# A change to a kernel

A Trainium2 kernel in raw Bass. Each change is traced through the code before it is run; then its result is given, and at the end why.

## The inputs

The reference program's inputs, by name, type and shape:

~~~text
L0_attn_a_x: float32 [32, 256, 128]
L0_attn_a_Wq: float32 [128, 128]
L0_attn_a_Wk: float32 [128, 128]
L0_attn_a_Wq2: float32 [128, 128]
L0_attn_a_Wk2: float32 [128, 128]
L0_attn_a_Wv: float32 [128, 128]
L0_attn_a_Wproj: float32 [128, 128]
L0_attn_b_W_charge: float32 [1, 128]
L0_attn_b_b_charge: float32 [1]
L0_attn_b_W_shell: float32 [64, 128]
L0_attn_b_b_shell: float32 [64]
L0_attn_b_omega: float32 [32, 64]
L0_attn_b_rff_bias: float32 [32]
L0_attn_b_W_combine: float32 [64, 320]
L0_attn_b_W_v: float32 [128, 128]
L0_attn_b_b_v: float32 [128]
L0_attn_b_W_out: float32 [128, 128]
L0_attn_b_b_out: float32 [128]
L0_attn_b_log_temp: float32 []
L0_ffn_centroids: float32 [8, 128]
L0_ffn_ln_g: float32 [128]
L0_ffn_ln_b: float32 [128]
L0_ffn_w1: float32 [8, 128, 512]
L0_ffn_b1: float32 [8, 512]
L0_ffn_w2: float32 [8, 512, 128]
L0_ffn_b2: float32 [8, 128]
~~~

## The kernel

This version passes the check below. Parts that the changes do not touch are left out, as marked.

~~~python
import math
from contextlib import ExitStack
import concourse.bass as bass
from concourse import mybir
F32 = mybir.dt.float32
BF16 = mybir.dt.bfloat16
I32 = mybir.dt.int32
U32 = mybir.dt.uint32
ALU = mybir.AluOpType
ACT = mybir.ActivationFunctionType
AX = mybir.AxisListType
P = 128
D = 128
B, T = 32, 256
TOKENS = B * T
TILES = TOKENS // P
PER = T // P
H = 16
DH = D // H
E = 8
CAP = TOKENS // E
F = 512
FC = F // P
SLOTS = CAP // P
# ... lines 25 to 28 left out
GROUP = 4
PASSES = 8
CANDS = 15
TAKEN = -1.5e38
ROUND = 1.5 * 2.0**23
TWO_PI = (6.28125, 0.0019350051879882812, 3.0199159819567e-07)
PI = 3.1415925
ROOM = 1
def wait_apart(eng, semaphore, value, passed):
    eng.wait_ge(semaphore, value)
    eng.sem_inc(passed, 1)
class Chain:
    def __init__(self, eng, sem):
        self.eng, self.sem, self.n = eng, sem, 0
# ... lines 43 to 48 left out
    def sem(name):
        used.append(nc.alloc_semaphore(name))
        return used[-1]
# ... lines 52 to 66 left out
        norm_rows = nc.dram_tensor("norm_rows", (TOKENS, D), F32, kind="Internal").ap()
        ffn_rows = nc.dram_tensor("ffn_rows", (TOKENS, D), F32, kind="Internal").ap()
# ... lines 69 to 99 left out
def statistics(nc, sem, k, tag, twice=False):
    with ExitStack() as ctx:
        def sb(name, shape, dt=F32):
            return ctx.enter_context(nc.sbuf_tensor(f"{name}_{tag}", shape, dt))
# ... lines 104 to 145 left out
        def sb(name, shape, dt=F32):
            return ctx.enter_context(nc.sbuf_tensor(f"{name}_aa", shape, dt))
        def ps(name):
            return ctx.enter_context(nc.psum_tensor(f"{name}_aa", [P, 512], F32))
# ... lines 150 to 188 left out
        passed = sem("aa_passed")
# ... lines 190 to 214 left out
                def turn(g, par, i, more):
                    if more:
                        queries(g + 1, 1 - par)
# ... lines 218 to 232 left out
                def turn(g, par, i, more):
                    for h in range(H):
                        wait_apart(pool, patt_done, H * g + h + 1, passed)
                        diag = patt[h % 4][:, :].rearrange("p (c q) -> p c q", q=P)[:, 0:3:2, :]
                        pool.affine_select(out=diag, in_=diag, pattern=[[0, 2], [1, P]], compare_op=ALU.is_ge,
                                           fill=0.0, base=0, channel_multiplier=-1).then_inc(masked, 1)
                        if more and h == 8:
                            keys(g + 1, 1 - par)
                        if more and h == 12:
                            queries(g + 1, 1 - par, (spread[par], 256 * i + 256))
# ... lines 243 to 390 left out
def normalise_for_experts(nc, sem, d, k, norm_rows, layer):
# ... lines 392 to 394 left out
    with ExitStack() as ctx:
        def sb(name, shape, dt=F32):
            return ctx.enter_context(nc.sbuf_tensor(f"{name}_{tag}", shape, dt))
        def ps(name):
            return ctx.enter_context(nc.psum_tensor(f"{name}_{tag}", [P, 512], F32))
        k = {**k, "rstd_1": sb("rstd_1", [P, TILES]), "rstd_2": sb("rstd_2", [P, TILES]), "shift_2": sb("shift_2", [P, TILES])}
        statistics(nc, sem, k, tag, twice=True)
        gain = sb("gain", [P, D])
        bias = sb("bias", [P, D])
# ... lines 404 to 408 left out
        p_t = [ps(f"p_t{i}") for i in range(2)]
# ... lines 410 to 420 left out
        rows = norm_rows.rearrange("(n p) d -> p n d", p=P)
# ... lines 422 to 425 left out
        with nc.Block() as block:
            @block.sync
            def _(sp):
# ... lines 429 to 434 left out
                sp.dma_start(bias[:], d["L0_ffn_ln_b"].rearrange("(a d) -> a d", a=1).broadcast_to([P, D])).then_inc(loaded, 16)
                sp.dma_start(cent[:], d["centroids_t"]).then_inc(loaded, 16)
                def turn(g, b, i):
                    sp.wait_ge(norm_done, g + 3)
                    sp.dma_start(rows[:, bass.ds(GROUP * g, GROUP), :], norm[b][:]).then_inc(stored[b], 16)
                plan(sp, turn)
                for counter in stored:
                    sp.wait_ge(counter, ROOM + 16 * (steps // NB))
            @block.vector
            def _(dve):
                dve.wait_ge(loaded, 48)
                def turn(g, b, i):
                    dve.wait_ge(gained_done, g + 1)
                    for j in range(GROUP):
                        n = GROUP * g + j
                        dve.tensor_scalar(raw[b % 2][:, j, :], k["x"][:, n, :], k["rstd_2"][:, bass.ds(n, 1)],
                                          k["shift_2"][:, bass.ds(n, 1)], ALU.mult, ALU.add).then_inc(raw_done, 1)
                    dve.wait_ge(raw_done, GROUP * g + GROUP)
                    dve.wait_ge(norm_done, g + 1)
                    dve.tensor_tensor(gained[b % 2][:], raw[b % 2][:], gain[:, None, :].broadcast_to([P, GROUP, D]),
                                      ALU.mult).then_inc(gained_done, 1)
                plan(dve, turn)
                dve.wait_ge(scored, steps + 2)
                dve.tensor_copy(k["scores"][:, :, :], p_sc[:, :].rearrange("p (n e) -> p e n", e=E)).then_inc(kept, 1)
            @block.gpsimd
            def _(pool):
                pool.wait_ge(loaded, 48)
                def turn(g, b, i):
                    pool.wait_ge(gained_done, g + 3)
                    pool.wait_ge(stored[b], ROOM + 16 * i)
                    pool.wait_ge(turned, g + 1)
                    pool.tensor_tensor(norm[b][:], gained[b % 2][:], bias[:, None, :].broadcast_to([P, GROUP, D]),
                                       ALU.add).then_inc(norm_done, 1)
                plan(pool, turn)
            @block.tensor
            def _(pe):
                pe.wait_ge(loaded, 48)
                def turn(g, b, i):
                    pe.wait_ge(norm_done, g + 3)
                    pe.wait_ge(copied, g + 1)
                    for j in range(GROUP):
                        mm = pe.transpose(p_t[b % 2][:, j * P:(j + 1) * P], norm[b][:, j, :], k["ident"][:])
                    mm.then_inc(turned, 1)
                    pe.wait_ge(copied, g + 3)
                    for j in range(GROUP):
                        mm = pe.matmul(p_sc[:, bass.ds((GROUP * g + j) * E, E)], norm_t[b % 2][:, j, :], cent[:],
                                       start=True, stop=True)
                    mm.then_inc(scored, 1)
                plan(pe, turn)
            @block.scalar
            def _(act):
                def turn(g, b, i):
                    act.wait_ge(raw_done, GROUP * g + GROUP)
                    for j in range(GROUP):
                        n = GROUP * g + j
                        act.activation(k["x"][:, n, :], k["x"][:, n, :], ACT.Identity, bias=k["shift"][:, bass.ds(n, 1)],
                                       scale=k["rstd_1"][:, bass.ds(n, 1)]).then_inc(x_done, 1)
                    act.wait_ge(turned, g + NB + 1)
                    act.wait_ge(scored, g + 1)
                    act.activation(norm_t[b % 2][:], p_t[b % 2][:, :].rearrange("p (j q) -> p j q", j=GROUP),
                                   ACT.Identity).then_inc(copied, 1)
# ... lines 496 to 501 stand in the diff
        def ps(name):
            return ctx.enter_context(nc.psum_tensor(f"{name}_{tag}", [P, 512], F32))
        first_cand = sb("first_cand", [P, CANDS])
        digits = sb("digits", [P, PASSES, CANDS], U32)
        weight = sb("weight", [P, PASSES])
        before = sb("before", [P, P], BF16)
        ones = sb("ones", [P, P], BF16)
        lanes = sb("lanes", [P, P], BF16)
        place = sb("place", [P, TILES, 2, SLOTS], BF16)
        eighth = sb("eighth", [P, 2, SLOTS], BF16)
        ones_f = sb("ones_f", [P, TILES])
        avail = sb("avail", [P, TILES])
        s = sb("s", [P, TILES])
        cand = sb("cand", [P, CANDS], U32)
# ... lines 516 to 539 stand in the diff
        w1 = [sb(f"w1_{i}", [P, F]) for i in range(2)]
        w2 = [sb(f"w2_{i}", [P, FC, D]) for i in range(2)]
        b1 = [sb(f"b1_{i}", [P, FC]) for i in range(2)]
        b2 = [sb(f"b2_{i}", [P, D]) for i in range(2)]
        rows = [sb(f"rows{i}", [P, SLOTS, D]) for i in range(2)]
        rows_t = sb("rows_t", [P, CAP])
        hid = sb("hid", [P, FC, CAP])
# ... lines 547 to 566 stand in the diff
        rt_done = sem(f"rows_turned_{tag}")
        rt_copied = sem(f"rows_t_copied_{tag}")
        up_done = sem(f"up_done_{tag}")
        gelu_done = sem(f"gelu_done_{tag}")
        down_done = sem(f"down_done_{tag}")
        y_copied = sem(f"y_copied_{tag}")
        y_ready = sem(f"y_ready_{tag}")
        scattered = [sem(f"scattered{i}_{tag}") for i in range(2)]
# ... lines 575 to 605 stand in the diff
                    sp.dma_start(b2[par][:], b2_src).then_inc(wl[par], 16)
                plan(sp, turn)
            @block.vector
            def _(dve):
                dve.wait_ge(consts, 16 * 7)
                dve.memset(ones[:], 1.0).then_inc(sv, 1)
# ... lines 612 to 775 stand in the diff
                    for m in range(8):
                        gelu(m)
                    copy_y(0)
                    copy_y(1)
# ... lines 780 to 808 stand in the diff
    per = TILES // steps
    with ExitStack() as ctx:
        buf = [ctx.enter_context(nc.sbuf_tensor(f"buf{i}_{tag}", [P, per, D], F32)) for i in range(4)]
        loaded = [sem(f"rows_loaded{i}_{tag}") for i in range(4)]
        added = sem(f"rows_added_{tag}")
        measured = sem(f"rows_measured_{tag}")
        stored = sem(f"out_stored_{tag}")
        rows = rows_dram.rearrange("(n p) d -> p n d", p=P)
        out_v = out.rearrange("b (t p) d -> p (b t) d", p=P) if out is not None else None
        with nc.Block() as block:
            @block.sync
            def _(sp):
                for g in range(steps):
                    if g >= 4:
                        sp.wait_ge(added, g - 3)
                    sp.dma_start(buf[g % 4][:], rows[:, g * per:(g + 1) * per, :]).then_inc(loaded[g % 4], 16)
            if out is not None:
                @block.scalar
                def _(act):
                    for g in range(steps):
                        act.wait_ge(added, g + 1)
                        act.dma_start(out_v[:, g * per:(g + 1) * per, :], k["x"][:, g * per:(g + 1) * per, :]).then_inc(stored, 16)
                    act.wait_ge(stored, 16 * steps)
            @block.vector
            def _(dve):
                for g in range(steps):
                    dve.wait_ge(loaded[g % 4], 16 * (g // 4) + 16)
                    part = k["x"][:, g * per:(g + 1) * per, :]
                    dve.tensor_tensor(part, part, buf[g % 4][:], ALU.add).then_inc(added, 1)
                    if out is None:
                        dve.wait_ge(added, g + 1)
                        for n in range(g * per, (g + 1) * per):
# ... lines 841 to 851 left out
def features(nc, d, k, sem, values, phases, powers, decay):
    W = FEAT + D
    steps = TILES // GROUP
    with ExitStack() as ctx:
        def sb(name, shape, dt=F32):
            return ctx.enter_context(nc.sbuf_tensor(f"{name}_fe", shape, dt))
        def ps(name):
            return ctx.enter_context(nc.psum_tensor(f"{name}_fe", [P, 512], F32))
# ... lines 860 to 878 left out
        p_t = [ps(f"p_t{i}") for i in range(2)]
# ... lines 880 to 1004 left out
def attend(nc, d, k, sem, values, phases, powers, decay):
    KC = 3
    with ExitStack() as ctx:
        def sb(name, shape, dt=F32):
            return ctx.enter_context(nc.sbuf_tensor(f"{name}_at", shape, dt))
        def ps(name):
            return ctx.enter_context(nc.psum_tensor(f"{name}_at", [P, 512], F32))
# ... lines 1012 to 1033 left out
        p_y = ps("p_y")
# ... lines 1035 to 1054 left out
        passed = sem("at_passed")
# ... lines 1056 to 1060 left out
        with nc.Block() as block:
# ... lines 1062 to 1090 left out
            def _(pe):
# ... lines 1092 to 1094 left out
                def turn(g, par):
# ... lines 1096 to 1115 left out
                    for c in range(3):
                        mm = pe.transpose(p_pt[:, c * P:(c + 1) * P], prob[par][:, c * P:(c + 1) * P], k["ident"][:])
# ... lines 1118 to 1125 left out
                    for t in range(PER):
                        mm = pe.matmul(p_y[:, t * D:(t + 1) * D], o_t[par][:, t * P:(t + 1) * P], w_out[:], start=True, stop=True)
# ... lines 1128 to 1147 left out
            def _(dve):
                def turn(g, par):
# ... lines 1150 to 1152 left out
                    dve.tensor_tensor_reduce(logit[par][:, P:384], p_s[par][:, P:384], decay[:], 1.0, -3.0e38,
                                             ALU.mult, ALU.max, top[par][:, 1:2]).then_inc(l_done, 1)
                    dve.wait_ge(l_done, ROOM + 2 * g + 2)
                    dve.tensor_scalar(ntop[par][:], top[par][:], -1.0, None, ALU.mult).then_inc(n_done, 1)
# ... lines 1157 to 1163 left out
                    for t in range(PER):
                        tile = bass.ds(PER * g + t, 1)
                        xs = k["x"][:, tile, :].rearrange("p a e -> p (a e)")
                        dve.scalar_tensor_tensor(xs, p_y[:, t * D:(t + 1) * D], rmass[par][:, t:t + 1], xs,
                                                 ALU.mult, ALU.add).then_inc(x_done, 1)
                    for t in range(PER):
                        dve.wait_ge(x_done, ROOM + 2 * g + t + 1)
                        tile = bass.ds(PER * g + t, 1)
# ... lines 1172 to 1174 left out
def _layouts(i):
    import numpy as np
    def rope_pair(w):
        t = np.asarray(w).T
        half = np.arange(D).reshape(H, 2, DH // 2)[:, ::-1, :].reshape(D)
        return np.stack([t, t[:, half]], 0)
# ... lines 1181 to 1199 left out
def _constants():
    import numpy as np
    bfloat16 = mybir.dt.np(BF16)
    c = {"c_ident": np.eye(P, dtype=np.float32)}
    inv = 1.0 / 10000.0 ** (np.arange(0, DH, 2, dtype=np.float32) / np.float32(DH))
    freqs = np.outer(np.arange(T, dtype=np.float32), inv.astype(np.float32)).astype(np.float32)
    cos, sin = np.cos(freqs).astype(np.float32).T, np.sin(freqs).astype(np.float32).T
    c["c_rope"] = np.stack([np.tile(np.concatenate([cos, cos]), (H, 1)),
                            np.tile(np.concatenate([sin, -sin]), (H, 1))], 1)
    keys = (np.arange(1, CANDS + 1, dtype=np.uint64) << 28).astype(np.uint32)
    bits = np.where(keys >> 31, keys ^ np.uint32(1 << 31), ~keys)
    c["c_first_cand"] = np.tile(bits.view(np.float32), (P, 1))
    shifts = 28 - 4 * np.arange(PASSES)
    dig = np.stack([(np.arange(1, CANDS + 1, dtype=np.uint64) << int(s)).astype(np.uint32) for s in shifts])
# ... lines 1214 to 1220 stand in the diff
    place[:, :, 1, :] = p[:, None, None]
    c["c_place"] = place.astype(bfloat16)
    c["c_eighth"] = np.tile(np.arange(SLOTS).astype(bfloat16), (P, 2, 1))
    q, m = np.arange(P)[:, None], np.arange(T)[None, :]
    c["c_decay"] = np.exp(np.float32(-0.3) * np.abs(q + P - m).astype(np.float32) / np.float32(10.0)).astype(np.float32)
    c["c_bar"] = np.where(p[:, None] < p[None, :], -1e30, 0.0).astype(bfloat16)
    c["c_ident_b"] = np.eye(P).astype(bfloat16)
    scale = math.sqrt(2.0 / (2 * RFF)) * math.sqrt(math.exp(-0.5))
# ... lines 1229 to 1249 left out
~~~

## The check

Each version is built for the chip and then run in the instruction-level simulator with its race detector on. The run must end, and the outputs must be finite and agree with the reference within bounds. A version can fail by a data race, a semaphore race, a deadlock, NaN or inf, wrong values, a read of memory that it has not written, or a refusal by the build. The simulator fills memory that was never written with NaN and refuses most reads of bytes that still belong to an earlier tile.

## Change 1, to the kernel above

~~~diff
--- before.py
+++ after.py
@@ -496,6 +496,8 @@
                 plan(act, turn)
 def experts(nc, sem, d, k, norm_rows, ffn_rows, layer):
     tag = f"e{layer}"
+    CHUNKS = 8
+    per = TILES // CHUNKS
     with ExitStack() as ctx:
         def sb(name, shape, dt=F32):
             return ctx.enter_context(nc.sbuf_tensor(f"{name}_{tag}", shape, dt))
@@ -516,24 +518,27 @@
         reach = sb("reach", [P, TILES, CANDS], BF16)
         count = sb("count", [P, CANDS])
         passed = sb("passed", [P, CANDS])
-        found_f = sb("found_f", [P, 1])
         found = sb("found", [P, 1], U32)
         prefix = sb("prefix", [P, 1], U32)
         flip = sb("flip", [P, 1], U32)
         above = sb("above", [P, TILES], BF16)
         equal = sb("equal", [P, TILES], BF16)
         total = sb("total", [P, TILES])
+        sure = sb("sure", [P, 1])
         need = sb("need", [P, 1])
         rank = sb("rank", [P, TILES])
         within = sb("within", [P, TILES])
-        chosen = sb("chosen", [P, TILES], BF16)
+        chosen = [sb(f"chosen{i}", [P, TILES], BF16) for i in range(2)]
+        upto = sb("upto", [P, TILES])
+        order = sb("order", [P, TILES])
         slot = sb("slot", [P, TILES])
         slot_i = sb("slot_i", [P, TILES], I32)
         low = sb("low", [P, TILES], I32)
         high = sb("high", [P, TILES], I32)
-        low_f = sb("low_f", [P, TILES])
-        high_f = sb("high_f", [P, TILES])
+        low_b = sb("low_b", [P, TILES], BF16)
+        high_b = sb("high_b", [P, TILES], BF16)
         lane_of = sb("lane_of", [P, TILES, P], BF16)
+        tile_is = sb("tile_is", [P, TILES, 2 * SLOTS], BF16)
         tile_of = sb("tile_of", [P, TILES, 2, SLOTS], BF16)
         tok_hi = sb("tok_hi", [P, SLOTS])
         index = [sb(f"index{i}", [P, SLOTS], U32) for i in range(2)]
@@ -547,20 +552,26 @@
         y = sb("y", [P, SLOTS, D])
         yb = [sb(f"yb{i}", [P, SLOTS, D]) for i in range(2)]
         p_cnt = ps("p_cnt")
-        p_pre = ps("p_pre")
-        p_tot = ps("p_tot")
-        p_idx = ps("p_idx")
+        p_rank = ps("p_rank")
+        p_list = ps("p_list")
         p_t = ps("p_t")
         p_h = [ps(f"p_h{i}") for i in range(2)]
-        p_y = ps("p_y")
+        p_y = [ps(f"p_y{i}") for i in range(2)]
+        p_idx = p_list[:, 2 * TILES:2 * TILES + 2 * SLOTS]
         consts = sem(f"consts_{tag}")
         wl = [sem(f"expert_loaded{i}_{tag}") for i in range(2)]
         reached = sem(f"reached_{tag}")
         counted = sem(f"counted_{tag}")
         sv = sem(f"search_step_{tag}")
+        lv = sem(f"list_step_{tag}")
+        prefixed = sem(f"prefixed_{tag}")
         marked = sem(f"marked_{tag}")
         ranked = sem(f"ranked_{tag}")
-        onehot = sem(f"onehot_{tag}")
+        chosen_done = sem(f"chosen_{tag}")
+        chosen_ranked = sem(f"chosen_ranked_{tag}")
+        slots_done = sem(f"slots_done_{tag}")
+        lanes_done = sem(f"lanes_done_{tag}")
+        tiles_done = sem(f"tiles_done_{tag}")
         listed = sem(f"listed_{tag}")
         index_done = sem(f"index_done_{tag}")
         gathered = [sem(f"gathered{i}_{tag}") for i in range(2)]
@@ -575,31 +586,38 @@
         scatters_seen = sem(f"scatters_seen_{tag}")
         wait_passed = sem(f"passed_{tag}")
         def plan(eng, turn):
-            turn(0, 0, 0, search=True, compute=False)
-            with eng.Fori(0, (E - 2) // 2) as i:
-                turn(2 * i + 1, 1, i, search=True, compute=True)
-                turn(2 * i + 2, 0, i + 1, search=True, compute=True)
-            turn(E - 1, 1, E // 2 - 1, search=False, compute=True)
-            turn(E, 0, E // 2, search=None, compute=True)
-        LINKS = 1 + 6 * PASSES + 2 - 1 + 1 + 6 + 14
+            for e in range(3):
+                turn(e, e % 2, e // 2)
+            with eng.Fori(0, (E - 4) // 2) as i:
+                turn(2 * i + 3, 1, i + 1)
+                turn(2 * i + 4, 0, i + 2)
+            for e in range(E - 1, E + 2):
+                turn(e, e % 2, e // 2)
+        def does(e):
+            if not isinstance(e, int):
+                return True, (e - 1,), True
+            lists = () if e == 0 or e > E - 1 else (e - 1,) if e < E - 1 else (e - 1, e)
+            return e < E - 1, lists, e >= 2
+        MARK_LINKS = 1 + 4 * PASSES + 3 + 1
+        SEARCH_LINKS = MARK_LINKS + 6
+        PREFIXES = PASSES - 2
+        LIST_LINKS = 8
         with nc.Block() as block:
             @block.sync
             def _(sp):
-                for counter in (y_ready, scatters_seen, rt_copied, y_copied, up_done, down_done, rt_done):
-                    sp.sem_inc(counter, ROOM)
                 for dst, src in ((first_cand, "c_first_cand"), (digits, "c_digits"), (weight, "c_weight"),
                                  (before, "c_before"), (lanes, "c_lanes"), (place, "c_place"), (eighth, "c_eighth")):
                     sp.dma_start(dst[:], d[src]).then_inc(consts, 16)
-                def turn(e, par, i, search, compute):
-                    if search is None:
+                def turn(e, par, half):
+                    if isinstance(e, int) and e >= E:
                         return
                     at = bass.ds(e, 1) if not isinstance(e, int) else slice(e, e + 1)
                     w1_src = d["L0_ffn_w1"][at, :, :].rearrange("a p f -> (a p) f")
                     w2_src = d["L0_ffn_w2"][at, :, :].rearrange("a (p c) n -> (a p) c n", c=FC)
                     b1_src = d["L0_ffn_b1"][at, :].rearrange("a (p c) -> (a p) c", c=FC)
                     b2_src = d["L0_ffn_b2"][at, :].broadcast_to([P, D])
-                    if not isinstance(e, int) or e > 0:
-                        sp.wait_ge(y_ready, ROOM + e - 1)
+                    if not isinstance(e, int) or e > 1:
+                        sp.wait_ge(y_ready, e - 1)
                     sp.dma_start(w1[par][:], w1_src).then_inc(wl[par], 16)
                     sp.dma_start(w2[par][:], w2_src).then_inc(wl[par], 16)
                     sp.dma_start(b1[par][:], b1_src).then_inc(wl[par], 16)
@@ -612,164 +630,221 @@
                 dve.memset(ones_f[:], 1.0).then_inc(sv, 1)
                 dve.memset(avail[:], -TAKEN).then_inc(sv, 1)
                 dve.wait_ge(sv, 3)
-                def turn(e, par, i, search, compute):
-                    if search is None:
-                        return
-                    base = 3 + LINKS * e
+                def listing(l, par):
+                    done = [0]
+                    def link(ins):
+                        done[0] += 1
+                        ins.then_inc(lv, 1)
+                        dve.wait_ge(lv, LIST_LINKS * l + done[0])
+                    def slots():
+                        dve.wait_ge(chosen_ranked, l + 1)
+                        link(dve.tensor_tensor_scan(upto[:], ones_f[:], p_list[:, TILES:2 * TILES], 0.0, ALU.mult, ALU.add))
+                        link(dve.tensor_tensor(order[:], upto[:], p_list[:, 0:TILES], ALU.add))
+                        link(dve.scalar_tensor_tensor(slot[:], order[:], 1.0, chosen[par][:], ALU.add, ALU.mult))
+                    def parts():
+                        link(dve.tensor_scalar(slot_i[:], slot[:], -1.0, None, ALU.add))
+                        dve.tensor_scalar(low[:], slot_i[:], P - 1, None, ALU.bitwise_and).then_inc(lv, 1)
+                        done[0] += 1
+                        link(dve.tensor_scalar(high[:], slot_i[:], 7, None, ALU.arith_shift_right))
+                    def narrow():
+                        dve.tensor_copy(low_b[:], low[:]).then_inc(lv, 1)
+                        done[0] += 1
+                        link(dve.tensor_copy(high_b[:], high[:]))
+                        if not isinstance(l, int) or l > 0:
+                            dve.wait_ge(tiles_done, l)
+                        dve.tensor_tensor(tile_is[:], high_b[:, :, None].broadcast_to([P, TILES, 2 * SLOTS]),
+                                          eighth[:].rearrange("p a b -> p (a b)")[:, None, :].broadcast_to([P, TILES, 2 * SLOTS]),
+                                          ALU.is_equal).then_inc(slots_done, 1)
+                    def lane_chunk(c):
+                        if c == 0 and (not isinstance(l, int) or l > 0):
+                            dve.wait_ge(listed, l)
+                        part = slice(c * per, (c + 1) * per)
+                        dve.tensor_tensor(lane_of[:, part, :], low_b[:, part, None].broadcast_to([P, per, P]),
+                                          lanes[:, None, :].broadcast_to([P, per, P]), ALU.is_equal).then_inc(lanes_done, 1)
+                    def result():
+                        dve.wait_ge(listed, l + 1)
+                        if not isinstance(l, int) or l > 1:
+                            dve.wait_ge(scatters_seen, l - 1)
+                        dve.tensor_scalar(tok_hi[:], p_idx[:, 0:SLOTS], float(P), None, ALU.mult).then_inc(index_done, 1)
+                        dve.wait_ge(index_done, 2 * l + 1)
+                        dve.tensor_tensor(index[par][:], tok_hi[:], p_idx[:, SLOTS:2 * SLOTS], ALU.add).then_inc(index_done, 1)
+                        assert done[0] == LIST_LINKS, done
+                    return slots, parts, narrow, lane_chunk, result
+                def turn(e, par, half):
+                    seek, lists, _ = does(e)
                     done = [0]
                     def link(ins):
                         done[0] += 1
                         ins.then_inc(sv, 1)
-                        dve.wait_ge(sv, base + done[0])
+                        dve.wait_ge(sv, 3 + SEARCH_LINKS * e + done[0])
+                    if isinstance(e, int) and e >= E:
+                        return
                     at = bass.ds(e, 1) if not isinstance(e, int) else slice(e, e + 1)
-                    if search:
-                        link(dve.tensor_tensor(s[:], k["scores"][:, at, :].rearrange("p a n -> p (a n)"), avail[:], ALU.min))
-                        for n in range(PASSES):
-                            c = (first_cand[:] if n == 0 else cand[:].bitcast(F32))[:, None, :].broadcast_to([P, TILES, CANDS])
-                            dve.tensor_tensor(reach[:], s[:, :, None].broadcast_to([P, TILES, CANDS]), c,
-                                              ALU.is_ge).then_inc(reached, 1)
-                            dve.wait_ge(counted, PASSES * e + n + 1)
-                            link(dve.tensor_reduce(count[:], p_cnt[:, 0:8 * CANDS].rearrange("p (n c) -> p c n", c=CANDS), AX.X, ALU.add))
-                            link(dve.tensor_scalar(passed[:], count[:], float(CAP), weight[:, n:n + 1], ALU.is_ge, ALU.mult))
-                            link(dve.tensor_reduce(found_f[:], passed[:], AX.X, ALU.add))
-                            link(dve.tensor_copy(found[:], found_f[:]))
-                            if n == 0:
-                                link(dve.tensor_scalar(flip[:].bitcast(I32), found[:].bitcast(I32), -1, 31, ALU.bitwise_xor, ALU.arith_shift_right))
-                                link(dve.tensor_scalar(flip[:].bitcast(I32), flip[:].bitcast(I32), -2**31, None, ALU.bitwise_or))
-                                link(dve.tensor_tensor(prefix[:], found[:], flip[:], ALU.bitwise_xor))
-                            else:
-                                link(dve.tensor_tensor(prefix[:], prefix[:], found[:], ALU.bitwise_xor))
-                            if n + 1 < PASSES:
-                                link(dve.tensor_scalar(cand[:], digits[:, n + 1, :], prefix[:, 0:1], None, ALU.bitwise_xor))
-                        limit = prefix[:].bitcast(F32)
-                        link(dve.tensor_scalar(above[:], s[:], limit, None, ALU.is_gt))
-                        dve.tensor_scalar(equal[:], s[:], limit, None, ALU.is_equal).then_inc(marked, 1)
-                        dve.wait_ge(ranked, 2 * e + 1)
-                        link(dve.tensor_reduce(need[:], p_idx[:, 0:TILES], AX.X, ALU.add))
-                        link(dve.tensor_scalar(need[:], need[:], -1.0, float(CAP), ALU.mult, ALU.add))
-                        link(dve.tensor_tensor_scan(total[:], ones_f[:], p_tot[:, 0:TILES], 0.0, ALU.mult, ALU.add))
-                        link(dve.tensor_tensor(rank[:], total[:], p_tot[:, 0:TILES], ALU.subtract))
-                        link(dve.tensor_tensor(rank[:], rank[:], p_pre[:, 0:TILES], ALU.add))
-                        link(dve.scalar_tensor_tensor(within[:], rank[:], need[:, 0:1], equal[:], ALU.is_lt, ALU.mult))
-                        dve.tensor_tensor(chosen[:], within[:], above[:], ALU.add).then_inc(marked, 1)
-                    else:
-                        dve.tensor_scalar(chosen[:], avail[:], 0.0, None, ALU.is_gt).then_inc(marked, 1)
-                    dve.wait_ge(ranked, 2 * e + 2 if search else 2 * E - 1)
-                    link(dve.tensor_tensor_scan(total[:], ones_f[:], p_tot[:, 0:TILES], 0.0, ALU.mult, ALU.add))
-                    link(dve.tensor_tensor(rank[:], total[:], p_tot[:, 0:TILES], ALU.subtract))
-                    link(dve.tensor_tensor(rank[:], rank[:], p_pre[:, 0:TILES], ALU.add))
-                    link(dve.scalar_tensor_tensor(slot[:], rank[:], 1.0, chosen[:], ALU.add, ALU.mult))
-                    link(dve.tensor_scalar(slot_i[:], slot[:], -1.0, None, ALU.add))
-                    link(dve.tensor_scalar(low[:], slot_i[:], P - 1, None, ALU.bitwise_and))
-                    link(dve.tensor_scalar(high[:], slot_i[:], 7, None, ALU.arith_shift_right))
-                    link(dve.tensor_copy(low_f[:], low[:]))
-                    link(dve.tensor_copy(high_f[:], high[:]))
-                    link(dve.tensor_tensor(lane_of[:], low_f[:, :, None].broadcast_to([P, TILES, P]),
-                                           lanes[:, None, :].broadcast_to([P, TILES, P]), ALU.is_equal))
-                    link(dve.tensor_tensor(tile_of[:].rearrange("p n a b -> p n (a b)"), high_f[:, :, None].broadcast_to([P, TILES, 2 * SLOTS]),
-                                           eighth[:].rearrange("p a b -> p (a b)")[:, None, :].broadcast_to([P, TILES, 2 * SLOTS]), ALU.is_equal))
-                    dve.tensor_tensor(tile_of[:], tile_of[:], place[:], ALU.mult).then_inc(onehot, 1)
-                    link(dve.tensor_scalar(slot[:], chosen[:], 2 * TAKEN, -TAKEN, ALU.mult, ALU.add))
-                    link(dve.tensor_tensor(avail[:], avail[:], slot[:], ALU.min))
-                    dve.wait_ge(listed, e + 1)
-                    if not isinstance(e, int) or e > 0:
-                        dve.wait_ge(scatters_seen, ROOM + e - 1)
-                    link(dve.tensor_scalar(tok_hi[:], p_idx[:, 0:SLOTS], float(P), None, ALU.mult))
-                    dve.tensor_tensor(index[par][:], tok_hi[:], p_idx[:, SLOTS:2 * SLOTS], ALU.add).then_inc(index_done, 1)
-                    assert not search or done[0] == LINKS, done
+                    if not seek:
+                        dve.tensor_scalar(chosen[par][:], avail[:], 0.0, None, ALU.is_gt).then_inc(chosen_done, 1)
+                        for l in lists:
+                            slots, parts, narrow, lane_chunk, result = listing(l, l % 2)
+                            slots(), parts(), narrow()
+                            for c in range(CHUNKS):
+                                lane_chunk(c)
+                            result()
+                        return
+                    windows = [[] for _ in range(PASSES)]
+                    if lists:
+                        slots, parts, narrow, lane_chunk, result = listing(lists[0], 1 - par)
+                        chunks = [lambda c=c: lane_chunk(c) for c in range(CHUNKS)]
+                        windows = [[slots], [parts, narrow], chunks[0:2], chunks[2:4], chunks[4:6], chunks[6:8], [], [result]]
+                    link(dve.tensor_tensor(s[:], k["scores"][:, at, :].rearrange("p a n -> p (a n)"), avail[:], ALU.min))
+                    for n in range(PASSES):
+                        c = (first_cand[:] if n == 0 else cand[:].bitcast(F32))[:, None, :].broadcast_to([P, TILES, CANDS])
+                        dve.tensor_tensor(reach[:], s[:, :, None].broadcast_to([P, TILES, CANDS]), c,
+                                          ALU.is_ge).then_inc(reached, 1)
+                        for piece in windows[n]:
+                            piece()
+                        dve.wait_ge(counted, PASSES * e + n + 1)
+                        link(dve.tensor_reduce(count[:], p_cnt[:, 0:8 * CANDS].rearrange("p (n c) -> p c n", c=CANDS), AX.X, ALU.add))
+                        link(dve.tensor_scalar(passed[:], count[:], float(CAP), weight[:, n:n + 1], ALU.is_ge, ALU.mult))
+                        with nc.allow_low_precision(reason="a digit times its weight is exact in both"):
+                            link(dve.tensor_reduce(found[:], passed[:], AX.X, ALU.add))
+                        if n == 0:
+                            link(dve.tensor_scalar(flip[:].bitcast(I32), found[:].bitcast(I32), -1, 31, ALU.bitwise_xor, ALU.arith_shift_right))
+                            link(dve.tensor_scalar(flip[:].bitcast(I32), flip[:].bitcast(I32), -2**31, None, ALU.bitwise_or))
+                            link(dve.tensor_tensor(prefix[:], found[:], flip[:], ALU.bitwise_xor))
+                            link(dve.tensor_scalar(cand[:], digits[:, 1, :], prefix[:, 0:1], None, ALU.bitwise_xor))
+                        elif n + 1 < PASSES:
+                            link(dve.tensor_scalar(cand[:], digits[:, n + 1, :], prefix[:, 0:1], found[:, 0:1],
+                                                   ALU.bitwise_xor, ALU.bitwise_xor))
+                            dve.tensor_tensor(prefix[:], prefix[:], found[:], ALU.bitwise_xor).then_inc(prefixed, 1)
+                            dve.wait_ge(prefixed, PREFIXES * e + n)
+                        else:
+                            link(dve.tensor_tensor(prefix[:], prefix[:], found[:], ALU.bitwise_xor))
+                    limit = prefix[:].bitcast(F32)
+                    dve.tensor_scalar(equal[:], s[:], limit, None, ALU.is_equal).then_inc(marked, 1)
+                    link(dve.tensor_scalar(above[:], s[:], limit, None, ALU.is_gt))
+                    dve.wait_ge(ranked, e + 1)
+                    link(dve.tensor_reduce(sure[:], p_rank[:, 2 * TILES:3 * TILES], AX.X, ALU.add))
+                    link(dve.tensor_scalar(need[:], sure[:], -1.0, float(CAP), ALU.mult, ALU.add))
+                    link(dve.tensor_tensor_scan(total[:], ones_f[:], p_rank[:, TILES:2 * TILES], 0.0, ALU.mult, ALU.add))
+                    link(dve.tensor_tensor(rank[:], total[:], p_rank[:, 0:TILES], ALU.add))
+                    link(dve.scalar_tensor_tensor(within[:], rank[:], need[:, 0:1], equal[:], ALU.is_lt, ALU.mult))
+                    dve.tensor_tensor(chosen[par][:], within[:], above[:], ALU.add).then_inc(chosen_done, 1)
+                    dve.wait_ge(chosen_done, e + 1)
+                    link(dve.scalar_tensor_tensor(avail[:], chosen[par][:], 2 * TAKEN, avail[:], ALU.mult, ALU.add))
+                    assert done[0] == SEARCH_LINKS, done
                 plan(dve, turn)
             @block.tensor
             def _(pe):
                 pe.wait_ge(consts, 16 * 7)
                 pe.wait_ge(sv, 3)
-                def turn(e, par, i, search, compute):
-                    o = 1 - par
-                    oi = i if par == 1 else i - 1
-                    c = e - 1
-                    def turn_rows(half):
-                        if half == 0:
-                            pe.wait_ge(gathered[o], 16 * SLOTS * (oi + 1))
-                            pe.wait_ge(wl[o], 64 * (oi + 1))
-                        pe.wait_ge(rt_copied, ROOM + 2 * c + half)
+                def turn(e, par, half):
+                    seek, lists, compute = does(e)
+                    c = e - 2
+                    def turn_rows(h):
+                        if h == 0:
+                            pe.wait_ge(gathered[par], 16 * SLOTS * half)
+                            pe.wait_ge(wl[par], 64 * half)
+                        if not isinstance(e, int) or c > 0 or h > 0:
+                            pe.wait_ge(rt_copied, 2 * c + h)
                         for j in range(4):
-                            mm = pe.transpose(p_t[:, j * P:(j + 1) * P], rows[o][:, 4 * half + j, :], k["ident"][:])
+                            mm = pe.transpose(p_t[:, j * P:(j + 1) * P], rows[par][:, 4 * h + j, :], k["ident"][:])
                         mm.then_inc(rt_done, 1)
                     def up(m):
-                        f, half = m % FC, m // FC
-                        pe.wait_ge(rt_copied, ROOM + 2 * c + half + 1)
+                        f, h = m % FC, m // FC
+                        pe.wait_ge(rt_copied, 2 * c + h + 1)
                         if m >= 2:
                             pe.wait_ge(gelu_done, 8 * c + m - 1)
-                        pe.matmul(p_h[m % 2][:], w1[o][:, f:F:FC], rows_t[:, half * 512:(half + 1) * 512],
+                        pe.matmul(p_h[m % 2][:], w1[par][:, f:F:FC], rows_t[:, h * 512:(h + 1) * 512],
                                   start=True, stop=True).then_inc(up_done, 1)
                     def down(t):
                         pe.wait_ge(gelu_done, 8 * c + (4 if t < 4 else 8))
-                        if t % 4 == 0:
-                            pe.wait_ge(y_copied, ROOM + 2 * c + t // 4)
+                        if t % 4 == 0 and (not isinstance(e, int) or c > 0):
+                            pe.wait_ge(y_copied, 2 * c - 1 + t // 4)
                         for f in range(FC):
-                            mm = pe.matmul(p_y[:, (t % 4) * D:(t % 4 + 1) * D], hid[:, f, t * P:(t + 1) * P], w2[o][:, f, :],
+                            mm = pe.matmul(p_y[t // 4][:, (t % 4) * D:(t % 4 + 1) * D], hid[:, f, t * P:(t + 1) * P], w2[par][:, f, :],
                                            start=(f == 0), stop=(f == FC - 1))
                         if t % 4 == 3:
                             mm.then_inc(down_done, 1)
-                    def ranks(marks, value):
-                        pe.wait_ge(marked, value)
-                        pe.matmul(p_pre[:, 0:TILES], before[:], marks[:], start=True, stop=True)
-                        return pe.matmul(p_tot[:, 0:TILES], ones[:], marks[:], start=True, stop=True)
-                    def choose():
-                        if search:
-                            ranks(equal, 2 * e + 1)
-                            pe.matmul(p_idx[:, 0:TILES], ones[:], above[:], start=True, stop=True).then_inc(ranked, 1)
-                            ranks(chosen, 2 * e + 2).then_inc(ranked, 1)
-                        else:
-                            ranks(chosen, 2 * E - 1).then_inc(ranked, 1)
-                        pe.wait_ge(onehot, e + 1)
-                        for n in range(TILES):
-                            mm = pe.matmul(p_idx[:, 0:2 * SLOTS], lane_of[:, n, :], tile_of[:, n, :, :].rearrange("p a b -> p (a b)"),
-                                           start=(n == 0), stop=(n == TILES - 1))
-                        mm.then_inc(listed, 1)
-                    pieces = [[], [lambda: turn_rows(0)], [lambda: turn_rows(1), lambda: up(0), lambda: up(1)],
-                              [lambda: up(2), lambda: up(3)], [lambda: up(4), lambda: up(5)],
-                              [lambda: up(6), lambda: up(7), lambda: down(0)],
-                              [lambda: down(1), lambda: down(2), lambda: down(3)],
-                              [lambda: down(4), lambda: down(5), lambda: down(6), lambda: down(7)]]
-                    if search is False:
-                        choose()
+                    def list_chunk(l, n):
+                        pe.wait_ge(lanes_done, CHUNKS * l + n + 1)
+                        if n == 0:
+                            pe.wait_ge(tiles_done, l + 1)
+                        for t in range(n * per, (n + 1) * per):
+                            mm = pe.matmul(p_idx, lane_of[:, t, :], tile_of[:, t, :, :].rearrange("p a b -> p (a b)"),
+                                           start=(t == 0), stop=(t == TILES - 1))
+                        if n == CHUNKS - 1:
+                            mm.then_inc(listed, 1)
+                    def rank_chosen(l, lpar):
+                        pe.wait_ge(chosen_done, l + 1)
+                        if not isinstance(l, int) or l > 0:
+                            pe.wait_ge(index_done, 2 * l)
+                        pe.matmul(p_list[:, 0:TILES], before[:], chosen[lpar][:], start=True, stop=True)
+                        pe.matmul(p_list[:, TILES:2 * TILES], ones[:], chosen[lpar][:], start=True, stop=True).then_inc(chosen_ranked, 1)
+                    pieces = [[] for _ in range(PASSES + 2)]
+                    if compute:
+                        pieces = [[lambda: turn_rows(0)], [lambda: turn_rows(1), lambda: up(0)],
+                                  [lambda: up(1), lambda: up(2)], [lambda: up(3), lambda: up(4)],
+                                  [lambda: up(5), lambda: up(6)], [lambda: up(7), lambda: down(0)],
+                                  [lambda: down(1), lambda: down(2)], [lambda: down(3), lambda: down(4)],
+                                  [lambda: down(5)], [lambda: down(6), lambda: down(7)]]
+                    if not seek:
+                        for l in lists:
+                            if l == E - 1:
+                                rank_chosen(l, l % 2)
+                            for n in range(CHUNKS):
+                                list_chunk(l, n)
+                        for piece in sum(pieces, []):
+                            piece()
+                        return
+                    if lists:
+                        l = lists[0]
+                        for n in range(2, 6):
+                            pieces[n + 1] = [lambda n=n: list_chunk(l, 2 * n - 4), lambda n=n: list_chunk(l, 2 * n - 3)] + pieces[n + 1]
                     for n in range(PASSES):
-                        if search:
-                            pe.wait_ge(reached, PASSES * e + n + 1)
-                            for q in range(8):
-                                mm = pe.matmul(p_cnt[:, 0:8 * CANDS], ones[:],
-                                               reach[:, q * 8:(q + 1) * 8, :].rearrange("p n c -> p (n c)"),
-                                               start=(q == 0), stop=(q == 7))
-                            mm.then_inc(counted, 1)
-                        if compute:
-                            for piece in pieces[n]:
-                                piece()
-                    if search:
-                        choose()
+                        pe.wait_ge(reached, PASSES * e + n + 1)
+                        for q in range(8):
+                            mm = pe.matmul(p_cnt[:, 0:8 * CANDS], ones[:],
+                                           reach[:, q * 8:(q + 1) * 8, :].rearrange("p n c -> p (n c)"),
+                                           start=(q == 0), stop=(q == 7))
+                        mm.then_inc(counted, 1)
+                        for piece in pieces[n]:
+                            piece()
+                    pe.wait_ge(marked, e + 1)
+                    pe.matmul(p_rank[:, 0:TILES], before[:], equal[:], start=True, stop=True)
+                    pe.matmul(p_rank[:, TILES:2 * TILES], ones[:], equal[:], start=True, stop=True)
+                    pe.wait_ge(sv, 3 + SEARCH_LINKS * e + MARK_LINKS)
+                    pe.matmul(p_rank[:, 2 * TILES:3 * TILES], ones[:], above[:], start=True, stop=True).then_inc(ranked, 1)
+                    for piece in pieces[PASSES]:
+                        piece()
+                    rank_chosen(e, par)
+                    for piece in pieces[PASSES + 1]:
+                        piece()
                 plan(pe, turn)
             @block.scalar
             def _(act):
-                def turn(e, par, i, search, compute):
+                def turn(e, par, half):
+                    _, _, compute = does(e)
                     if not compute:
                         return
-                    o = 1 - par
-                    oi = i if par == 1 else i - 1
-                    c = e - 1
-                    def copy_rows(half):
-                        act.wait_ge(rt_done, ROOM + 2 * c + half + 1)
-                        act.wait_ge(up_done, ROOM + 8 * c)
-                        act.activation(rows_t[:, half * 512:(half + 1) * 512], p_t[:], ACT.Identity).then_inc(rt_copied, 1)
+                    c = e - 2
+                    later = not isinstance(e, int) or c > 0
+                    def copy_rows(h):
+                        act.wait_ge(rt_done, 2 * c + h + 1)
+                        if later:
+                            act.wait_ge(up_done, 8 * c)
+                        act.activation(rows_t[:, h * 512:(h + 1) * 512], p_t[:], ACT.Identity).then_inc(rt_copied, 1)
                     def gelu(m):
-                        f, half = m % FC, m // FC
-                        act.wait_ge(up_done, ROOM + 8 * c + m + 1)
-                        act.wait_ge(down_done, ROOM + 2 * c)
-                        act.wait_ge(wl[o], 64 * (oi + 1))
-                        act.activation(hid[:, f, half * 512:(half + 1) * 512], p_h[m % 2][:], ACT.Gelu_apprx_tanh,
-                                       bias=b1[o][:, f:f + 1]).then_inc(gelu_done, 1)
-                    def copy_y(half):
-                        act.wait_ge(down_done, ROOM + 2 * c + half + 1)
-                        act.wait_ge(y_ready, ROOM + c)
-                        act.activation(y[:, 4 * half:4 * half + 4, :], p_y[:, :].rearrange("p (t n) -> p t n", n=D),
+                        f, h = m % FC, m // FC
+                        act.wait_ge(up_done, 8 * c + m + 1)
+                        if later:
+                            act.wait_ge(down_done, 2 * c)
+                        act.wait_ge(wl[par], 64 * half)
+                        act.activation(hid[:, f, h * 512:(h + 1) * 512], p_h[m % 2][:], ACT.Gelu_apprx_tanh,
+                                       bias=b1[par][:, f:f + 1]).then_inc(gelu_done, 1)
+                    def copy_y(h):
+                        act.wait_ge(down_done, 2 * c + h + 1)
+                        if later:
+                            act.wait_ge(y_ready, c)
+                        act.activation(y[:, 4 * h:4 * h + 4, :], p_y[h][:, :].rearrange("p (t n) -> p t n", n=D),
                                        ACT.Identity).then_inc(y_copied, 1)
                     copy_rows(0)
                     copy_rows(1)
@@ -780,29 +855,40 @@
                 plan(act, turn)
             @block.gpsimd
             def _(pool):
-                def turn(e, par, i, search, compute):
+                pool.wait_ge(consts, 16 * 7)
+                def list_and_gather(l, lpar, seen):
+                    pool.wait_ge(slots_done, l + 1)
+                    if not isinstance(l, int) or l > 0:
+                        pool.wait_ge(listed, l)
+                    pool.tensor_tensor(tile_of[:].rearrange("p n a b -> p n (a b)"), tile_is[:],
+                                       place[:].rearrange("p n a b -> p n (a b)"), ALU.mult).then_inc(tiles_done, 1)
+                    if not isinstance(l, int) or l > 1:
+                        pool.wait_ge(scattered[lpar], 16 * SLOTS * seen)
+                        pool.sem_inc(scatters_seen, 1)
+                        pool.wait_ge(rt_done, 2 * l - 2)
+                    wait_apart(pool, index_done, 2 * l + 2, wait_passed)
+                    for j in range(SLOTS):
+                        pool.indirect_dma_start(rows[lpar][:, j, :], None, norm_rows,
+                                                bass.IndirectOffsetOnAxis(ap=index[lpar][:, j:j + 1], axis=0)).then_inc(gathered[lpar], 16)
+                def scatter(c, par, half):
+                    pool.wait_ge(y_copied, 2 * c + 2)
+                    pool.wait_ge(wl[par], 64 * half)
+                    pool.tensor_tensor(yb[par][:], y[:], b2[par][:, None, :].broadcast_to([P, SLOTS, D]), ALU.add).then_inc(y_ready, 1)
+                    wait_apart(pool, y_ready, c + 1, wait_passed)
+                    for j in range(SLOTS):
+                        pool.indirect_dma_start(ffn_rows, bass.IndirectOffsetOnAxis(ap=index[par][:, j:j + 1], axis=0),
+                                                yb[par][:, j, :], None).then_inc(scattered[par], 16)
+                def turn(e, par, half):
+                    _, lists, compute = does(e)
+                    if lists:
+                        list_and_gather(lists[0], 1 - par, half - 1 + par)
                     if compute:
-                        o = 1 - par
-                        oi = i if par == 1 else i - 1
-                        c = e - 1
-                        pool.wait_ge(y_copied, ROOM + 2 * c + 2)
-                        pool.wait_ge(wl[o], 64 * (oi + 1))
-                        pool.tensor_tensor(yb[o][:], y[:], b2[o][:, None, :].broadcast_to([P, SLOTS, D]), ALU.add).then_inc(y_ready, 1)
-                        wait_apart(pool, y_ready, ROOM + c + 1, wait_passed)
-                        for j in range(SLOTS):
-                            pool.indirect_dma_start(ffn_rows, bass.IndirectOffsetOnAxis(ap=index[o][:, j:j + 1], axis=0),
-                                                    yb[o][:, j, :], None).then_inc(scattered[o], 16)
-                    if search is not None:
-                        if compute:
-                            pool.wait_ge(rt_done, ROOM + 2 * e - 2)
-                        wait_apart(pool, index_done, e + 1, wait_passed)
-                        for j in range(SLOTS):
-                            pool.indirect_dma_start(rows[par][:, j, :], None, norm_rows,
-                                                    bass.IndirectOffsetOnAxis(ap=index[par][:, j:j + 1], axis=0)).then_inc(gathered[par], 16)
-                    if compute:
-                        pool.wait_ge(scattered[o], 16 * SLOTS * (oi + 1))
-                        pool.sem_inc(scatters_seen, 1)
+                        scatter(e - 2, par, half)
+                    for l in lists[1:]:
+                        list_and_gather(l, par, half)
                 plan(pool, turn)
+                for par in range(2):
+                    pool.wait_ge(scattered[par], 16 * SLOTS * (E // 2))
 def add_rows(nc, sem, k, rows_dram, out, layer):
     tag = f"r{layer}"
     steps = 8
@@ -1214,7 +1300,7 @@
     c["c_digits"] = np.tile(dig, (P, 1, 1))
     c["c_weight"] = np.tile((2.0 ** shifts).astype(np.float32), (P, 1))
     p = np.arange(P)
-    c["c_before"] = (p[:, None] < p[None, :]).astype(bfloat16)
+    c["c_before"] = ((p[:, None] < p[None, :]) - 1.0).astype(bfloat16)
     c["c_lanes"] = np.tile(p.astype(bfloat16), (P, 1))
     place = np.zeros((P, TILES, 2, SLOTS), np.float32)
     place[:, :, 0, :] = np.arange(TILES)[None, :, None]
~~~

### Trace

1. The hunks in order:
   - Buffers: `found_f` goes. `sure`, `upto`, `order` and `tile_is` come. `chosen` becomes two buffers, and `low_b`/`high_b` become BF16.
   - PSUM: `p_rank`, `p_list` and two `p_y` replace `p_pre`, `p_tot`, `p_idx` and `p_y`. `p_idx` becomes a slice of `p_list`.
   - Semaphores: `lv`, `prefixed`, `chosen_done`, `chosen_ranked`, `slots_done`, `lanes_done`, `tiles_done` come, and `onehot` goes.
   - `plan` and `does`: three static turns, a loop over turns 3 to 6, then static turns 7, 8, 9. Listing runs one turn behind the search, compute two behind.
   - sync: the ROOM increments go, and the `y_ready` wait shifts.
   - vector: listing pieces are placed in windows of the search.
   - tensor: list chunks, `rank_chosen` and ten compute slots.
   - scalar: waits without ROOM, and `p_y[h]`.
   - gpsimd: `list_and_gather`, then `scatter`, then further lists, then a final wait.
   - Constant: `c_before` becomes 0 or -1.

2. Space and operands. Eight PSUM names of one 2 KiB bank each (`p_cnt`, `p_rank`, `p_list`, `p_t`, two `p_h`, two `p_y`) fill exactly eight banks. `p_list` uses 64+64+16 = 144 fp32 of 512, `p_rank` 192. The largest SBUF addition is `tile_is` at 64·16·2 = 2048 bytes a partition; the total cannot be formed from the printed lines. The Pool multiply reads only SBUF (`tile_is`, `place`). Each Vector instruction has at most one tensor input in PSUM: `order` takes `upto` from SBUF and `p_list` from PSUM. The two pointer scalars `prefix` and `found` are both U32, and the Trainium skill requires one dtype for two [P, 1] scalars.

3. Do the link counts match? Search: 1 for `s`; pass 0 gives 3+4 = 7; passes 1 to 6 give 4 each, 24; pass 7 gives 4; `above` 1. The sum is 37, and `MARK_LINKS` = 1+32+3+1 = 37. Then `sure`, `need`, `total`, `rank`, `within`, `avail` make 6. Listing: 3+3+2 = 8. `prefixed` runs for n = 1 to 6, giving 6 = `PREFIXES`. All agree.

4. Values. With `before` equal to -1 for p >= q, the inclusive scan plus `p_rank[:, 0:TILES]` gives the exclusive rank within a column plus earlier columns, so the separate subtract is correctly dropped. `cand` is formed from the old `prefix` xor `found`, which equals the new prefix. `avail` goes from 1.5e38 to -1.5e38 once chosen, within fp32.

5. Is `p_list` overwritten too early? `rank_chosen(e)` waits `pe.wait_ge(index_done, 2 * l)`, so list e-1 has been read out of `p_idx`. The chunks write `p_idx` only after `lanes_done`, which follows the reads in `slots`. The first chunk's `start=(t == 0)` clears bits over the bank, but the two rank products are single matmuls already consumed, so no open group suffers.

6. Do slot reuses hold for gathers and scatters? Turn 3: l = 2, `lpar` 0, seen = 1-1+1 = 1, so scatter 0 (issued in turn 2) is waited. Turn 4: l = 3, half 2, seen = 2-1+0 = 1, scatter 1. Turn 7: l = 6, seen = 3, scatters 0, 2, 4. `rt_done >= 2l-2` says the rows of expert l-2 have been turned. `index[par]` is guarded by `scatters_seen >= l-1`, which Pool raises before it waits on `index_done`. These hold.

7. Weights and compute: expert c = e-2 needs `wl[par] >= 64*half`; turn 2 has 64, turn 3 has 64, turn 4 has 128. The reload for expert e waits `y_ready >= e-1`, that is, expert e-2 finished. `p_y[0]` for c = 1 waits `y_copied >= 1` and `p_y[1]` waits 2. `hid`, `rows_t` and `y` keep their waits `down_done >= 2c`, `up_done >= 8c`, `y_ready >= c`.

8. Progress in a middle turn, e = 4: the Vector queue raises `slots_done` to 4 in window 1. Pool multiplies and raises `tiles_done` to 4, and PE takes chunks 0 and 1 in `pieces[3]`, after pass 3. Chunks 6 and 7 need `lanes_done` 32, issued in window 5, and PE takes them after pass 6; `result` in window 7 then finds `listed` 4. Pool gathers, then waits `y_copied` 6 for c = 2, which PE finishes in `pieces[9]` without needing Pool. No cycle here.

9. Turn 7 is different: `does(7)` gives seek False, lists (6, 7), compute True, c = 5. PE takes the branch `if not seek:`. It runs `for l in lists:` over both lists, and only afterwards `for piece in sum(pieces, []): piece()`, which holds all the matmuls of expert 5. So `list_chunk(7, 0)` stands before `turn_rows(0)` for c = 5.

10. What does that chunk wait for? `pe.wait_ge(tiles_done, l + 1)` is `tiles_done >= 8`. Its only incrementer is Pool's multiply in `list_and_gather`, once a list: lists 0 to 6 give 7. The eighth is `for l in lists[1:]: list_and_gather(l, par, half)`, which in Pool's turn 7 comes after `scatter(e - 2, par, half)`.

11. Can Pool pass `scatter(5, 1, 3)`? It begins with `pool.wait_ge(y_copied, 2 * c + 2)`, that is 12. Experts 0 to 4, computed in turns 2 to 6, give 10. The remaining two come from `copy_y(0)` and `copy_y(1)` for c = 5, which wait `down_done >= 11` and 12. Those increments are in PE's pieces of turn 7, behind the chunk of step 10. So PE waits for Pool, Pool waits for ACT, and ACT waits for PE.

12. Does another producer break the cycle? Vector in turn 7 raises `chosen_done` to 8, lists 6, gets through `slots_done` 8 and `lanes_done` 64, then waits `listed >= 8`; it never touches `tiles_done` or `y_copied`. List 6 completes: `tiles_done` 7 and `index_done` 14 arrive, so Pool does reach `scatter(5)` and stops there. Sync needs nothing more: it returns for e >= 8 and its turn 7 waits `y_ready >= 6`, itself unmet, since only experts 0 to 4 have given 5. The cycle depends on no timing.

13. Remaining places: turns 8 and 9 have no lists and would run c = 6 and 7 plainly, and the closing Pool wait of 16·8·4 = 512 per parity matches four scatters each. They are not reached.

14. Weighing: no fault appears in memory ordering, counts, values or operand legality on the printed lines. The order in turn 7 is a certain three-way cycle among `tiles_done` 8, `y_copied` 12 and `down_done` 11. The forecast is a hang in the experts stage.

Verdict before the run: it deadlocks (chance of passing: 3 in 100).

### Result

The version deadlocked.

~~~text
DeadlockException: Deadlock detected!
simulate(): machine quiescent with 40 timeline(s) still parked — deadlock:
  core 0 I-3188: parked on SemWait { wait: SyncWait { sync_type: semaphore, id: 125, ant_name: Some("y_ready_e0"), wait_mode: sem_ge_imm, wait_value: Some(6), wait_reg: None }, receive_overhead_ns: 0 }
  core 0 I-4261: parked on SemWait { wait: SyncWait { sync_type: semaphore, id: 115, ant_name: Some("listed_e0"), wait_mode: sem_ge_imm, wait_value: Some(8), wait_reg: None }, receive_overhead_ns: 11 }
  core 0 I-5398: parked on SemWait { wait: SyncWait { sync_type: semaphore, id: 114, ant_name: Some("tiles_done_e0"), wait_mode: sem_ge_imm, wait_value: Some(8), wait_reg: None }, receive_overhead_ns: 29 }
~~~

## Trying a fix

Steps 9 to 12 already found it: PE is I-5398 on `tiles_done_e0` 8, DVE is I-4261 on `listed_e0` 8, and sync is I-3188 on `y_ready_e0` 6. Expert 5's pieces must precede `list_chunk(7, 0)`; Pool's `scatter(5)` can then pass.

~~~diff
--- before.py
+++ after.py
@@ -788,4 +788,6 @@
                                   [lambda: down(5)], [lambda: down(6), lambda: down(7)]]
                     if not seek:
+                        for piece in sum(pieces, []):
+                            piece()
                         for l in lists:
                             if l == E - 1:
@@ -793,6 +795,4 @@
                             for n in range(CHUNKS):
                                 list_chunk(l, n)
-                        for piece in sum(pieces, []):
-                            piece()
                         return
                     if lists:
~~~

Expert 5 needs only gather 5, its weights and `y_ready` 5, all supplied by turn 6. PE then finishes list 6, Pool passes `index_done` 14 and `scatter(5)`, and `tiles_done` reaches 8. Turns 8 and 9 have no lists, so they keep their order. No count or buffer changes. The remaining risk is a value error or race that the hang hid, in code never run to its end. Chance of passing: 87 in 100.

The patched version passed the check.

The run confirms that the three-way wait is gone and that turns 8 and 9 finish; it was not run on a chip. The patch cures the fault, but also puts list 6's chunks behind expert 5, where only list 7's had to stand. "must precede" is too strong: Pool's multiply for list 7 could precede the scatter. "needs only" omits ACT's `up_done` 40 and `down_done` 10 and PE's `rt_copied` 10 and `y_copied` 9 and 10, all met by the work of turn 6.

## Why change 1 failed

The rule is that each queue stops at an unmet wait, so the increment that would meet it must not depend, directly or through other queues, on work that the waiting queue holds after that wait. It comes from the code and the message. Before the change Vector raised `onehot` itself, with no Pool step between, so `choose()` could stand ahead of the matmuls. The Trainium skill's debugging-hangs page names unsatisfiable semaphore waits as a cause, so a chip would hang too (not run).

The trace in hindsight. The forecast was right. Steps 9 to 11 decided it, and their numbers recount: `tiles_done` 7 against 8 and `y_copied` 10 against 12. So does step 12's `y_ready` 5 against 6. The link counts 37, 43 and 8 hold too. One remark is false as written: step 12 says that the Vector queue never touches `tiles_done`, but `narrow` waits on it with `dve.wait_ge(tiles_done, l)`, at 7 for list 7, which is met; the queue only never raises it, so the finding stands. The patched version's pass settles for this check the link counts, slot reuse and PSUM sharing of steps 3 to 8, and the turns 8 and 9 that step 13 left unreached. The finding rests on no left-out line.

To carry over. When a software pipeline is re-staged across engines, trace its special first and last turns separately: where one turn carries two lists, compare the order of work on each queue and follow every wait to a producer that is not itself behind that wait.
